# A change to a kernel

A Trainium2 kernel in Tile for eight cores. Each change is traced through the code before it is run; then its result is given, and at the end why.

## The inputs

From the reference program:

~~~python
kernel_name = 'mk_xattn_ffn_d1_seqx_r2_a729a8'
~~~

The reference program's inputs, by name, type and shape, before any split over the cores:

~~~text
x: bfloat16 [8, 1024, 512]
ctx_768: bfloat16 [8, 64, 384]
L0_xattn_Wq: bfloat16 [512, 512]
L0_xattn_bq: bfloat16 [512]
L0_xattn_Wk: bfloat16 [384, 512]
L0_xattn_bk: bfloat16 [512]
L0_xattn_Wv: bfloat16 [384, 512]
L0_xattn_bv: bfloat16 [512]
L0_xattn_Wo: bfloat16 [512, 512]
L0_xattn_bo: bfloat16 [512]
L0_ffn_W1: bfloat16 [512, 2048]
L0_ffn_b1: bfloat16 [2048]
L0_ffn_quantum_phases: bfloat16 [2048]
L0_ffn_quantum_weights_real: bfloat16 [2048]
L0_ffn_quantum_weights_imag: bfloat16 [2048]
L0_ffn_W2: bfloat16 [2048, 512]
L0_ffn_b2: bfloat16 [512]
~~~

## The kernel

This version passes the check below.

~~~python
import math
from contextlib import ExitStack
from concourse import mybir
from concourse.dve_ops import TENSOR_ADD_SAT
from concourse.libnrt import PhysicalAddress, get_dma_mask_from_physical, logical_to_physical_core_id
from concourse.masks import make_identity
F32, BF16, I32 = mybir.dt.float32, mybir.dt.bfloat16, mybir.dt.int32
ACT = mybir.ActivationFunctionType
ALU = mybir.AluOpType
ET = mybir.EngineType
TURN = 6.28318
A_TURN = 0.1 / (2 * math.pi)
BIG = 3.3895e38
P, D, S, NT, HD, DFF, KEYS, CC = 128, 512, 1024, 8, 32, 2048, 64, 384
COL = 0.00052
LAT_SAME, LAT_X, HOLD = 0.13, 0.18, 0.4
def input_shard_spec():
    b = ("core_a", "core_b", "hbm")
    return {"x": (b, None, None), "ctx_768": (b, None, None)}
class Buf:
    def __init__(self, make=None, tag=None):
        self.make, self.tag, self.writers, self.users, self.ap_ = make, tag, [], [], None
        self.left, self.end, self.live = 0, 0.0, False
    @property
    def ap(self):
        if self.ap_ is None:
            self.ap_ = self.make()
        return self.ap_
class Op:
    pass
class Planner:
    def __init__(self, caps):
        self.ops, self.caps = [], caps
    def op(self, eng, prio, fn, r=(), w=(), rw=(), after=(), table=None, lat=0.0):
        o = Op()
        o.eng, o.prio, o.fn, o.table, o.lat = eng, prio, fn, table, lat
        o.deps = list(after)
        for b in list(r) + list(rw):
            o.deps += b.writers
        for b in rw:
            o.deps += b.users
        o.bufs = list(dict.fromkeys(list(r) + list(w) + list(rw)))
        for b in o.bufs:
            b.users.append(o)
            b.left += 1
        for b in list(w) + list(rw):
            b.writers.append(o)
        o.deps = [d for d in dict.fromkeys(o.deps) if d is not o]
        o.done, o.i = None, len(self.ops)
        self.ops.append(o)
        return o
    def plan(self):
        free = {}
        table = "exp"
        slots = {t: [0.0] * n for t, n in self.caps.items()}
        kids, ready, left = {}, [], {}
        for o in self.ops:
            left[o] = len(o.deps)
            for d in o.deps:
                kids.setdefault(d, []).append(o)
            if not o.deps:
                ready.append(o)
        order = []
        def start(o, e):
            t = free.get(e, 0.0)
            for d in o.deps:
                t = max(t, d.done + d.lat + (LAT_SAME if d.on == e else LAT_X))
            need = {}
            for b in o.bufs:
                if b.tag and not b.live:
                    need[b.tag] = need.get(b.tag, 0) + 1
            for tag, n in need.items():
                if len(slots[tag]) < n:
                    return None
                t = max(t, sorted(slots[tag])[n - 1] + (LAT_X if sorted(slots[tag])[n - 1] else 0))
            return t
        while ready:
            cand = []
            for o in ready:
                best = None
                for e, dur in o.eng.items():
                    t = start(o, e)
                    if t is None:
                        continue
                    if o.table and o.table != table:
                        dur += 1.3
                    if best is None or t + dur < best[0]:
                        best = (t + dur, t, e)
                if best:
                    cand.append((best[1], o, best[2], best[0]))
            assert cand, "planner is stuck"
            t0, o0, e0, _ = min(cand, key=lambda c: (c[0], c[1].prio, c[1].i))
            t, o, e, end = min((c for c in cand if c[2] == e0 and c[0] <= t0 + 0.02), key=lambda c: (c[1].prio, c[1].i))
            hot = [c for c in cand if c[2] == e0 and c[1].prio <= o.prio - 4 and c[0] < t + HOLD * (end - t)]
            if hot:
                t, o, e, end = min(hot, key=lambda c: (c[0], c[1].prio, c[1].i))
            if o.table:
                table = o.table
            for b in o.bufs:
                if b.tag and not b.live:
                    slots[b.tag].sort()
                    slots[b.tag].pop(0)
                    b.live = True
            o.on, o.t, o.done = e, t, end
            free[e] = end
            order.append(o)
            ready.remove(o)
            for b in o.bufs:
                b.left -= 1
                b.end = max(b.end, end + o.lat)
                if b.tag and not b.left:
                    slots[b.tag].append(b.end)
            for k in kids.get(o, ()):
                left[k] -= 1
                if not left[k]:
                    ready.append(k)
        assert len(order) == len(self.ops)
        return sorted(order, key=lambda o: (o.t, o.i))
def kernel(tc, ins, outs):
    nc = tc.nc
    x, ctx, out = ins["x"], ins["ctx_768"], outs[0]
    g = lambda n: ins["L0_xattn_" + n]
    f = lambda n: ins["L0_ffn_" + n]
    pe, dve, act, pool = nc.tensor, nc.vector, nc.scalar, nc.gpsimd
    caps = {"ps": 8, "big": 4, "aT": 4, "fr": 3, "ki": 2, "sv": 3, "z": 2, "hn": 3, "on": 2, "h2": 2, "f1": 5, "sm": 8}
    pl = Planner(caps)
    with ExitStack() as es:
        con = es.enter_context(tc.sbuf_pool(name="con", bufs=1))
        work = es.enter_context(tc.sbuf_pool(name="work", bufs=2))
        ps = es.enter_context(tc.psum_pool(name="ps", bufs=8))
        def W(shape, dt, tag):
            return Buf(lambda: work.tile(shape, dt, name=tag, tag=tag, bufs=caps[tag]), tag)
        def PS(shape, dt=F32):
            return Buf(lambda: ps.tile(shape, dt, name="ps", tag="ps", bufs=8), "ps")
        def C(shape, dt, name):
            t = con.tile(shape, dt, name=name)
            b = Buf()
            b.ap_ = t
            return b
        def sub(ap):
            b = Buf()
            b.ap_ = ap
            return b
        def sub0():
            b = Buf()
            b.ap_ = True
            return b
        xs = con.tile([P, NT, D], BF16, name="xs")
        xv = x[0].rearrange("(t p) d -> p t d", p=P)
        ctxs, wq, wo = C([KEYS, CC], BF16, "ctxs"), C([P, 4, D], BF16, "wq"), C([P, 4, D], BF16, "wo")
        wkv = W([P, 2, 4, D], BF16, "big")
        wvB = sub0()
        w1, w2 = C([P, 4, DFF], BF16, "w1"), C([P, 16, D], BF16, "w2")
        prA, prB = C([8, P], BF16, "prA"), C([64, P], BF16, "prB")
        bvr, bob, b2b = C([1, D], BF16, "bvr"), C([P, D], BF16, "bob"), C([P, D], BF16, "b2b")
        xt = [sub(xs[:, t, :]) for t in range(NT)]
        ot = [sub(xs[:, t, :]) for t in range(NT)]
        recv = con.tile([P, 7, NT, D], BF16, name="recv")
        def load(q, arrive, fn, w):
            o = pl.op({q + "dma%d" % len(pl.ops): arrive}, -1, None, w=w)
            fn()
            return o
        kp = lambda ap: ap.rearrange("(k p) n -> p k n", p=P)
        row = lambda ap: ap.rearrange("(o c) -> o c", o=1)
        col = lambda ap: ap.rearrange("(r c) -> r c", c=P)
        sp = nc.sync
        load("sp", 2.7, lambda: sp.dma_start(out=xs[:, 0, :], in_=xv[:, 0, :]), xt[0:1])
        load("ac", 3.2, lambda: act.dma_start(out=xs[:, 1:4, :], in_=xv[:, 1:4, :]), xt[1:4])
        load("sp", 4.2, lambda: sp.dma_start(out=ctxs.ap[:], in_=ctx[0]), [ctxs])
        load("ac", 5.2, lambda: act.dma_start(out=wkv.ap[:, 0, 0:3, :], in_=kp(g("Wk")[:, :])), [wkv])
        load("sp", 5.2, lambda: sp.dma_start(out=prA.ap[0:4, :], in_=col(g("bq")[:])), [prA])
        load("ac", 7.0, lambda: act.dma_start(out=wq.ap[:], in_=kp(g("Wq")[:, :])), [wq])
        load("sp", 5.2, lambda: sp.dma_start(out=prA.ap[4:8, :], in_=col(g("bk")[:])), [prA])
        load("ac", 9.8, lambda: act.dma_start(out=wkv.ap[:, 1, 0:3, :], in_=kp(g("Wv")[:, :])), [wvB])
        load("sp", 8.5, lambda: sp.dma_start(out=xs[:, 4:8, :], in_=xv[:, 4:8, :]), xt[4:8])
        load("sp", 9.8, lambda: sp.dma_start(out=bvr.ap[:], in_=row(g("bv")[:])), [bvr])
        load("sp", 11.0, lambda: sp.dma_start(out=bob.ap[:], in_=g("bo")[:].partition_broadcast(P)), [bob])
        load("sp", 12.0, lambda: sp.dma_start(out=wo.ap[:], in_=kp(g("Wo")[:, :])), [wo])
        for r0, n in enumerate(("b1", "quantum_phases", "quantum_weights_real", "quantum_weights_imag")):
            load("sp", 13.5, lambda: sp.dma_start(out=prB.ap[16 * r0:16 * r0 + 16, :], in_=col(f(n)[:])), [prB])
        load("sp", 14.5, lambda: sp.dma_start(out=b2b.ap[:], in_=f("b2")[:].partition_broadcast(P)), [b2b])
        ident, ones, mhalf = C([P, P], BF16, "ident"), C([1, P], BF16, "ones"), C([P, 4], F32, "mhalf")
        vbd = C([P, 2, 4, 66], BF16, "vbd")
        dve.memset(mhalf.ap[:], -0.5)
        dve.memset(ones.ap[:], 1.0)
        dve.memset(vbd.ap[:], 0.0)
        for j in range(2):
            dve.memset(vbd.ap[j * KEYS:(j + 1) * KEYS, :, :, 33 * j + 32:33 * j + 33], 1.0)
        make_identity(nc, ident.ap[:])
        warm = PS([P, D])
        vflat = vbd.ap[:].rearrange("p a b c -> p (a b c)")
        def warmup(e):
            for _ in range(9):
                pe.matmul(warm.ap[:], lhsT=vflat[:, 0:P], rhs=vflat[:, 0:D], start=True, stop=True)
        pl.op({"PE": 4.0}, -1, warmup, w=[warm])
        def transposes(pr, src_ap, dst_ap, n, w, r_src, w_dst, engines=("ACT", "DVE"), part=P, xbar=False):
            if xbar:
                return pl.op({"SP": 1.16}, pr, lambda e: sp.dma_start_transpose(out=dst_ap(), in_=src_ap()[:]), r=[r_src], w=[w_dst], lat=1.5)
            pt = PS([P, 4, P], BF16)
            def tp(e):
                for k in range(n):
                    pe.transpose(pt.ap[:, k, 0:part] if part < P else pt.ap[:, k, :], src_ap()[:, k * P:(k + 1) * P], ident.ap[0:part, 0:part])
            pl.op({"PE": n * 0.07}, pr, tp, r=[r_src, ident], w=[pt])
            cost = {"ACT": 0.06 + n * P / 1200, "DVE": 0.07 + n * P / 1920}
            def ev(e):
                (act.copy if e == "ACT" else dve.tensor_copy)(dst_ap(), pt.ap[:, 0:n, 0:part])
            return pl.op({e: cost[e] for e in engines}, pr, ev, r=[pt], w=[w_dst])
        bqk = C([P, 8], F32, "bqk")
        ptA = PS([P, 4, P], BF16)
        pl.op({"PE": 0.07}, 0, lambda e: pe.transpose(ptA.ap[:, 0, 0:8], prA.ap[:, :], ident.ap[0:8, 0:8]), r=[prA, ident], w=[ptA])
        pl.op({"DVE": 0.1}, 0, lambda e: dve.tensor_copy(bqk.ap[:], ptA.ap[:, 0, 0:8]), r=[ptA], w=[bqk])
        bq, bk = bqk.ap[:, 0:4], bqk.ap[:, 4:8]
        ctxT = C([P, 3, P], BF16, "ctxT")
        kT = C([P, 4, KEYS], BF16, "kT")
        ptc = PS([P, 4, P], BF16)
        def tctx(e):
            for k in range(3):
                pe.transpose(ptc.ap[:, k, 0:KEYS], ctxs.ap[:, k * P:(k + 1) * P], ident.ap[0:KEYS, 0:KEYS])
        pl.op({"PE": 0.2}, 5, tctx, r=[ctxs, ident], w=[ptc])
        for h in range(2):
            def ev(e, h=h):
                (act.copy if e == "ACT" else dve.tensor_copy)(ctxT.ap[:, :, h * KEYS:(h + 1) * KEYS], ptc.ap[:, 0:3, 0:KEYS])
            pl.op({"ACT": 0.22, "DVE": 0.17}, 5, ev, r=[ptc], w=[ctxT])
        for m in range(4):
            pk = PS([P, D])
            def mm(e, m=m, pk=pk):
                for k in range(3):
                    pe.matmul(pk.ap[:, 0:KEYS], lhsT=wkv.ap[:, 0, k, m * P:(m + 1) * P], rhs=ctxT.ap[:, k, 0:KEYS], start=k == 0, stop=k == 2)
            pl.op({"PE": 0.2}, 5, mm, r=[wkv, ctxT], w=[pk])
            def ev(e, m=m, pk=pk):
                if e == "ACT":
                    act.activation(kT.ap[:, m, :], pk.ap[:, 0:KEYS], ACT.Identity, bias=bk[:, m:m + 1], scale=1.0)
                else:
                    dve.tensor_scalar(out=kT.ap[:, m, :], in0=pk.ap[:, 0:KEYS], scalar1=bk[:, m:m + 1], scalar2=None, op0=ALU.add)
            pl.op({"ACT": 0.2, "DVE": 0.19}, 5, ev, r=[pk, bqk], w=[kT])
        pv = PS([P, D])
        def mmv(e):
            for k in range(3):
                pe.matmul(pv.ap[:], lhsT=ctxT.ap[:, k, :], rhs=wkv.ap[:, 1, k, :], start=k == 0, stop=False)
            pe.matmul(pv.ap[:], lhsT=ones.ap[:], rhs=bvr.ap[:], start=False, stop=True)
        pl.op({"PE": 4 * 512 * COL}, 5, mmv, r=[wkv, wvB, ctxT, bvr, ones], w=[pv])
        for j in range(2):
            for m2 in range(2):
                def ev(e, j=j, m2=m2):
                    pr = slice(j * KEYS, (j + 1) * KEYS)
                    c0 = (2 * m2 + j) * P
                    (act.copy if e == "ACT" else dve.tensor_copy)(vbd.ap[pr, m2, :, 33 * j:33 * j + 32], pv.ap[pr, c0:c0 + P].rearrange("p (r d) -> p r d", d=HD))
                pl.op({"ACT": 0.18, "DVE": 0.2}, 5, ev, r=[pv], w=[vbd])
        def stats(pr, srcs, eng_src):
            n = len(srcs)
            sm = W([P, 32], F32, "sm")
            st = lambda i: sm.ap[:, 6 * i:6 * i + 6]
            mv = lambda i: sm.ap[:, 12 + 2 * i:14 + 2 * i]
            b1_ = []
            for i, (b, ap) in enumerate(srcs):
                pl.op({"DVE": 0.61}, pr, lambda e, i=i, ap=ap: dve.bn_stats(out=st(i), in_=ap()), r=[b], w=[sm])
            for i, (b, ap) in enumerate(srcs):
                pl.op({"DVE": 0.08}, pr, lambda e, i=i: dve.bn_aggr(out=mv(i), in_=st(i)), rw=[sm])
            pl.op({"DVE": 0.075}, pr, lambda e: dve.tensor_scalar(out=sm.ap[:, 16:16 + n], in0=sm.ap[:, 13:13 + 2 * n:2] if n > 1 else sm.ap[:, 13:14], scalar1=1e-5, scalar2=None, op0=ALU.add), rw=[sm])
            pl.op({"Pool": 0.5 if n == 1 else 0.67}, pr, lambda e: pool.tensor_tensor(out=sm.ap[:, 20:20 + n], in0=sm.ap[:, 16:16 + n], in1=mhalf.ap[:, 0:n], op=ALU.pow), rw=[sm])
            pl.op({"DVE": 0.08}, pr, lambda e: dve.scalar_tensor_tensor(out=sm.ap[:, 24:24 + n], in0=sm.ap[:, 12:12 + 2 * n:2] if n > 1 else sm.ap[:, 12:13], scalar=-1.0, in1=sm.ap[:, 20:20 + n], op0=ALU.mult, op1=ALU.mult), rw=[sm])
            return sm, lambda i: sm.ap[:, 20 + i:21 + i], lambda i: sm.ap[:, 24 + i:25 + i]
        def scale(e, dst, src, rstd, nmr):
            if e == "ACT":
                act.activation(dst, src, ACT.Identity, bias=nmr, scale=rstd)
                return
            (dve if e == "DVE" else pool).tensor_scalar(out=dst, in0=src, scalar1=rstd, scalar2=nmr, op0=ALU.mult, op1=ALU.add)
        xb = con.tile([P, NT, D], F32, name="xb")
        xbB = [sub(xb[:, t, :]) for t in range(NT)]
        pTt = [W([P, 2, 4, D], BF16, "big") for _ in range(2)]
        qTt = [W([P, 4, D], BF16, "aT") for _ in range(2)]
        hTt = [W([P, 4, D], BF16, "aT") for _ in range(2)]
        exps = []
        def attn1(c, lo, n, pr):
            hT, qT, pT = hTt[c], qTt[c], pTt[c]
            cs = slice(lo, lo + n)
            hTg, qTg = [], []
            step = 1 if c == 0 else 2
            for t0 in range(c * 4 + lo // P, c * 4 + (lo + n) // P, step):
                sm, rstd, nmr = stats(pr, [(xt[t0 + i], lambda i=i, t0=t0: xs[:, t0 + i, :]) for i in range(step)], None)
                for i in range(step):
                    t = t0 + i
                    hn = W([P, D], BF16, "hn")
                    pl.op({"DVE": 0.33} if c == 0 else {"DVE": 0.33, "Pool": 0.75}, pr, lambda e, t=t, i=i, hn=hn, rstd=rstd, nmr=nmr: scale(e, hn.ap[:], xs[:, t, :], rstd(i), nmr(i)), r=[xt[t], sm], w=[hn])
                    k0 = (t - 4 * c) * P
                    hTg.append(transposes(pr, lambda hn=hn: hn.ap, lambda k0=k0: hT.ap[:, :, k0:k0 + P], 4, None, hn, hT, xbar=c == 1))
            for m in range(4):
                pq = PS([P, D])
                def mm(e, m=m, pq=pq):
                    for k in range(4):
                        pe.matmul(pq.ap[:, 0:n], lhsT=wq.ap[:, k, m * P:(m + 1) * P], rhs=hT.ap[:, k, cs], start=k == 0, stop=k == 3)
                o = pl.op({"PE": 4 * n * COL}, pr, mm, r=[wq], w=[pq], after=hTg)
                o.bufs.append(hT); hT.users.append(o); hT.left += 1
                def ev(e, m=m, pq=pq):
                    if e == "ACT":
                        act.activation(qT.ap[:, m, cs], pq.ap[:, 0:n], ACT.Identity, bias=bq[:, m:m + 1], scale=1.0)
                    else:
                        dve.tensor_scalar(out=qT.ap[:, m, cs], in0=pq.ap[:, 0:n], scalar1=bq[:, m:m + 1], scalar2=None, op0=ALU.add)
                qTg.append(pl.op({"ACT": 0.145 + n / 1200, "DVE": 0.13 + n / 960}, pr, ev, r=[pq, bqk], w=[qT]))
            res = []
            for m2 in range(2):
                sc = [PS([P, D]) for _ in range(4)]
                def mm(e, m2=m2, sc=sc):
                    for j in range(2):
                        m = 2 * m2 + j
                        for r in range(4):
                            rr = slice(32 * r, 32 * r + 32)
                            pe.matmul(sc[r].ap[j * KEYS:(j + 1) * KEYS, 0:n], lhsT=kT.ap[rr, m, :], rhs=qT.ap[rr, m, cs], start=True, stop=True)
                o = pl.op({"PE": 0.15 + 2 * n * COL}, pr, mm, r=[kT], w=sc, after=qTg[2 * m2:2 * m2 + 2])
                o.bufs.append(qT); qT.users.append(o); qT.left += 1
                for r in range(4):
                    e_ = pl.op({"ACT": 0.05 + n / 1200}, pr, lambda e, m2=m2, r=r, s=sc[r]: act.activation(pT.ap[:, m2, r, cs], s.ap[:, 0:n], ACT.Exp, scale=HD ** -0.5),
                               r=[sc[r]], w=[pT], table="exp")
                    exps.append(e_)
                    res.append(e_)
            return res, hTg
        h2Tt = [C([P, 4, D], BF16, "h2T%d" % c) for c in range(2)]
        oTt = [W([P, 4, D], BF16, "aT") for _ in range(2)]
        def attn2(c, i, ready, pr):
            t, ts = c * 4 + i, slice(i * P, (i + 1) * P)
            by_pe = c == 1
            pT, oT = pTt[c], oTt[c]
            on = W([P, 2, 2, 4, HD], BF16, "on")
            sm = W([P, 32], F32, "sm")
            rc = lambda m2: sm.ap[:, 8 * m2:8 * m2 + 8].rearrange("p (r j) -> p r j", j=2)
            for m2 in range(2):
                po = PS([P, 4, 2, 33])
                def mm(e, m2=m2, po=po):
                    for r in range(4):
                        pe.matmul(po.ap[:, r, :, :], lhsT=pT.ap[:, m2, r, ts], rhs=vbd.ap[:, m2, r, :], start=True, stop=True)
                o = pl.op({"PE": 0.16}, pr, mm, r=[vbd], w=[po], after=ready[4 * m2:4 * m2 + 4])
                o.bufs.append(pT); pT.users.append(o); pT.left += 1
                a = pl.op({"DVE": 0.12}, pr, lambda e, m2=m2, po=po: dve.reciprocal(rc(m2), po.ap[:, :, :, 32]), r=[po], w=[sm])
                pl.op({"DVE": 0.34}, pr, lambda e, m2=m2, po=po: dve.tensor_tensor(
                    out=on.ap[:, m2, :, :, :].rearrange("p j r d -> p r j d"), in0=po.ap[:, :, :, 0:32],
                    in1=rc(m2).unsqueeze(3).to_broadcast([P, 4, 2, HD]), op=ALU.mult), r=[po, sm], w=[on], after=[a])
            tp = transposes(pr, lambda: on.ap[:].rearrange("p a b c d -> p (a b c d)"), lambda: oT.ap[:, :, ts], 4, None, on, oT, xbar=c == 1)
            pa = PS([P, D])
            def mm(e):
                for k in range(4):
                    pe.matmul(pa.ap[:], lhsT=oT.ap[:, k, ts], rhs=wo.ap[:, k, :], start=k == 0, stop=k == 3 and not by_pe)
                if by_pe:
                    pe.matmul(pa.ap[:], lhsT=ident.ap[:], rhs=xs[:, t, :], start=False, stop=False)
                    pe.matmul(pa.ap[:], lhsT=ident.ap[:], rhs=bob.ap[:], start=False, stop=True)
            o = pl.op({"PE": (6 if by_pe else 4) * D * COL}, pr, mm, r=[wo, xt[t], bob] if by_pe else [wo], w=[pa], after=[tp])
            o.bufs.append(oT); oT.users.append(o); oT.left += 1
            if by_pe:
                pl.op({"ACT": 0.48}, pr, lambda e: act.copy(xb[:, t, :], pa.ap[:]), r=[pa], w=[xbB[t]])
            else:
                pl.op({"Pool": 1.11}, pr - 1, lambda e: pool.tensor_tensor(out=xb[:, t, :], in0=xs[:, t, :], in1=bob.ap[:], op=ALU.add), r=[bob, xt[t]], w=[xbB[t]])
                pl.op({"DVE": 0.61}, pr, lambda e: dve.tensor_tensor(out=xb[:, t, :], in0=pa.ap[:], in1=xb[:, t, :], op=ALU.add), r=[pa], rw=[xbB[t]])
            sm2, rstd, nmr = stats(pr, [(pa, lambda: pa.ap[:])] if by_pe else [(xbB[t], lambda: xb[:, t, :])], None)
            h2 = W([P, D], BF16, "h2")
            pl.op({"DVE": 0.46, "ACT": 0.71}, pr, lambda e: scale(e, h2.ap[:], xb[:, t, :], rstd(0), nmr(0)), r=[xbB[t], sm2], w=[h2])
            return transposes(pr, lambda: h2.ap, lambda: h2Tt[c].ap[:, :, ts], 4, None, h2, h2Tt[c], xbar=c == 1)
        prT = C([P, 64], F32, "prT")
        phb = C([P, 8, 16], F32, "phb")
        ti = C([P, 16], I32, "ti")
        ptB = PS([P, 4, P], BF16)
        fb, fs, cq = phb.ap[:, 0, :], phb.ap[:, 1, :], phb.ap[:, 2, :]
        b1 = prT.ap[:, 0:16]
        def phases():
            pl.op({"PE": 0.07}, 25, lambda e: pe.transpose(ptB.ap[:, 0, 0:64], prB.ap[:, :], ident.ap[0:64, 0:64]), r=[prB, ident], w=[ptB])
            pl.op({"DVE": 0.14}, 25, lambda e: dve.tensor_copy(prT.ap[:], ptB.ap[:, 0, 0:64]), r=[ptB], w=[prT])
            th, wre, wim = (prT.ap[:, 16 * i:16 * i + 16] for i in (1, 2, 3))
            tt, tq, sn, cs = (phb.ap[:, i, :] for i in (3, 4, 5, 6))
            def angles(e):
                for dst, ph in ((tt, 0.0), (tq, 0.25)):
                    dve.tensor_scalar(out=ti.ap[:], in0=th, scalar1=1.0 / (2 * math.pi), scalar2=ph, op0=ALU.mult, op1=ALU.add)
                    dve.scalar_tensor_tensor(out=dst, in0=th, scalar=1.0 / (2 * math.pi), in1=ti.ap[:], op0=ALU.mult, op1=ALU.subtract)
                dve.tensor_scalar(out=tq, in0=tq, scalar1=0.25, scalar2=None, op0=ALU.add)
                dve.scalar_tensor_tensor(out=fb, in0=b1, scalar=A_TURN, in1=tt, op0=ALU.mult, op1=ALU.add)
                dve.tensor_scalar(out=fs, in0=fb, scalar1=TURN, scalar2=None, op0=ALU.mult)
            def sines(e):
                act.activation(sn, tt, ACT.Sin, scale=TURN)
                act.activation(cs, tq, ACT.Sin, scale=TURN)
            def weights(e):
                dve.tensor_mul(cs, cs, wre)
                dve.tensor_mul(sn, sn, wim)
                dve.tensor_add(cs, cs, sn)
                dve.scalar_tensor_tensor(out=cq, in0=cs, scalar=0.1, in1=wim, op0=ALU.mult, op1=ALU.mult)
            pl.op({"DVE": 1.2}, 25, angles, r=[prT], w=[phb])
            o = pl.op({"ACT": 0.25}, 25, sines, rw=[phb], after=exps, table="sin")
            pl.op({"DVE": 0.7}, 25, weights, r=[prT], rw=[phb])
            return o
        def ffn1(c, pr, h2ops, first):
            acts = [W([P, 8, D], BF16, "big") for _ in range(2)]
            done = []
            for k in range(16):
                ph = Buf(lambda: ps.tile([P, D], F32, name="ps", tag="ps", bufs=8), "ps")
                lim = Buf(None, "f1")
                ki, fr, sv, z = W([P, D], I32, "ki"), W([P, D], F32, "fr"), W([P, D], BF16, "sv"), W([P, D], BF16, "z")
                ac = acts[k // 8]
                def mm(e, k=k, ph=ph):
                    for kk in range(4):
                        pe.matmul(ph.ap[:], lhsT=w1.ap[:, kk, k * P:(k + 1) * P], rhs=h2Tt[c].ap[:, kk, :], start=kk == 0, stop=kk == 3)
                pl.op({"PE": 4 * D * COL}, pr + k * 0.1, mm, r=[w1], w=[ph, lim], after=h2ops)
                def ki_(e, k=k, ph=ph, ki=ki):
                    if e == "ACT":
                        act.activation(ki.ap[:], ph.ap[:], ACT.Identity, bias=fb[:, k:k + 1], scale=A_TURN)
                    else:
                        dve.tensor_scalar(out=ki.ap[:], in0=ph.ap[:], scalar1=A_TURN, scalar2=fb[:, k:k + 1], op0=ALU.mult, op1=ALU.add)
                pl.op({"ACT": 0.572}, pr + k * 0.1, ki_, r=[ph, phb], w=[ki])
                pl.op({"DVE": 0.602}, pr + k * 0.1, lambda e, ph=ph, ki=ki, fr=fr: dve.scalar_tensor_tensor(
                    out=fr.ap[:], in0=ph.ap[:], scalar=A_TURN, in1=ki.ap[:], op0=ALU.mult, op1=ALU.subtract), r=[ph, ki], w=[fr])
                pl.op({"ACT": 0.614}, pr + k * 0.1, lambda e, k=k, fr=fr, sv=sv: act.activation(
                    sv.ap[:], fr.ap[:], ACT.Sin, bias=fs[:, k:k + 1], scale=TURN), r=[fr, phb], w=[sv], table="sin", after=[first])
                pl.op({"Pool": 0.745}, pr + k * 0.1, lambda e, k=k, sv=sv, z=z: pool.tensor_scalar(
                    out=z.ap[:], in0=sv.ap[:], scalar1=cq[:, k:k + 1], scalar2=b1[:, k:k + 1], op0=ALU.mult, op1=ALU.add), r=[sv, phb], w=[z])
                done.append(pl.op({"DVE": 0.602}, pr + k * 0.1, lambda e, k=k, z=z, ph=ph, ac=ac: dve.custom_op(
                    TENSOR_ADD_SAT, out=ac.ap[:, k % 8, :], in0=z.ap[:], in1=ph.ap[:], s0=BIG, s1=0.0), r=[z, ph, lim], w=[ac]))
            return acts, done
        def add_b2(c, after, engs):
            for t in range(4 * c, 4 * c + 4):
                pl.op(engs, 35, lambda e, t=t: (dve if e == "DVE" else pool).tensor_tensor(out=xb[:, t, :], in0=xb[:, t, :], in1=b2b.ap[:], op=ALU.add), r=[b2b], rw=[xbB[t]], after=after)
        PIECES = [(t, 0, D) for t in range(NT - 1)] + [(NT - 1, 0, D // 2), (NT - 1, D // 2, D)]
        def ffn2(c, pr, acts, done):
            for t, lo, hi in PIECES:
                i = t - 4 * c
                if not 0 <= i < 4:
                    continue
                po = PS([P, D])
                for q in range(4):
                    def mm(e, q=q, po=po, i=i, lo=lo, hi=hi):
                        for k in range(4 * q, 4 * q + 4):
                            pe.matmul(po.ap[:, 0:hi - lo], lhsT=acts[k // 8].ap[:, k % 8, i * P:(i + 1) * P], rhs=w2.ap[:, k, lo:hi], start=k == 0, stop=k == 15)
                    o = pl.op({"PE": 4 * (hi - lo) * COL}, pr + i, mm, r=[w2], w=[po], after=done[4 * q:4 * q + 4])
                    b = acts[q // 2]
                    o.bufs.append(b); b.users.append(o); b.left += 1
                pl.op({"DVE": 0.07 + (hi - lo) / 960}, pr + i, lambda e, po=po, t=t, lo=lo, hi=hi: dve.tensor_tensor(
                    out=xs[:, t, lo:hi], in0=po.ap[:, 0:hi - lo], in1=xb[:, t, lo:hi], op=ALU.add), r=[po, xbB[t]], w=[ot[t]])
        def send(cc, k):
            t, lo, hi = PIECES[k]
            for arm in tc.SwitchCoreId([ET.Pool, ET.SP], n=128):
                rank = arm.logical % 8
                base = arm.logical - rank
                dst = logical_to_physical_core_id(base, arm.node_id_4)
                dpa = PhysicalAddress.from_phys(dst, arm.node_id_4)
                if rank:
                    cc.remote_dma(recv[:, rank - 1, t, lo:hi], xs[:, t, lo:hi], remote_sem=cc.sems[k], pid=dpa.pnc, routing_id=dpa.rid,
                                  dma_engine_mask=get_dma_mask_from_physical(arm.pa.phys, dst))
                else:
                    if k == 0:
                        cc.wait_entry_barrier(synchronizes=[recv[:]])
                    inc = 0
                    for r in range(1, 8):
                        src = logical_to_physical_core_id(base + r, arm.node_id_4)
                        inc += bin(get_dma_mask_from_physical(src, dst)).count("1")
                    nc.sync.dma_start(out=out[0, t * P:(t + 1) * P, lo:hi], in_=xs[:, t, lo:hi])
                    cc.wait_inc(cc.sems[k], inc, acquire=[recv[:, :, t, lo:hi]])
                    nc.sync.dma_start(out=out[1:8, t * P:(t + 1) * P, lo:hi].rearrange("b p d -> p b d"), in_=recv[:, :, t, lo:hi])
        def wload(w_, src, n, after):
            for h in range(2):
                pl.op({"SP": 0.57}, 15, lambda e, h=h: sp.dma_start(out=w_.ap[:, n * h:n * h + n, :], in_=kp(f(src)[n * h * P:n * (h + 1) * P, :])), w=[w_], after=after, lat=6.5)
        rA = [attn1(0, 0, 256, 1)[0], attn1(0, 256, 256, 2)[0]]
        rB, hTB = attn1(1, 0, 512, 10)
        wload(w1, "W1", 2, hTB)
        first = phases()
        hA = [attn2(0, i, rA[i // 2], 3 + 0.5 * i) for i in range(4)]
        aA, dA = ffn1(0, 20, hA, first)
        hB = [attn2(1, i, rB, 12 + 0.5 * i) for i in range(4)]
        wload(w2, "W2", 8, hB)
        aB, dB = ffn1(1, 30, hB, first)
        add_b2(0, dA[12:13], {"Pool": 1.11})
        add_b2(1, dB[14:15], {"Pool": 1.11})
        ffn2(0, 40, aA, dA)
        ffn2(1, 50, aB, dB)
        order = pl.plan()
        print("planned", max(o.done for o in order))
        last = max(i for i, o in enumerate(order) if o.on == "SP")
        with tc.manual_schedule(engines={ET.PE, ET.DVE, ET.Activation, ET.Pool, ET.SP}):
            for o in order[:last + 1]:
                if o.fn is not None:
                    o.fn(o.on)
            with tc.collective(replica_groups=[list(range(8))], shared_outs=[recv[:]], sems=len(PIECES)) as cc:
                for o in order[last + 1:]:
                    o.fn(o.on)
                for k in range(len(PIECES)):
                    send(cc, k)
~~~

## The check

Each version is built for the chip and then run in the instruction-level simulator with its race detector on. The run must end, and the outputs must be finite and agree with the reference within bounds. A version can fail by a data race, a semaphore race, a deadlock, NaN or inf, wrong values, a read of memory that it has not written, or a refusal by the build. The simulator fills memory that was never written with NaN and refuses most reads of bytes that still belong to an earlier tile. Tile gives a tile its slot at its first write; tiles of one tag take their slots in the order in which the code first writes them, while other ready work may be reordered; a deadlock over slots is found when the kernel is built.

## Change 1, to the kernel above

~~~diff
--- before.py
+++ after.py
@@ -31,9 +31,9 @@
 class Planner:
     def __init__(self, caps):
         self.ops, self.caps = [], caps
-    def op(self, eng, prio, fn, r=(), w=(), rw=(), after=(), table=None, lat=0.0):
+    def op(self, eng, prio, fn, r=(), w=(), rw=(), after=(), table=None, lat=0.0, also=()):
         o = Op()
-        o.eng, o.prio, o.fn, o.table, o.lat = eng, prio, fn, table, lat
+        o.eng, o.prio, o.fn, o.table, o.lat, o.also = eng, prio, fn, table, lat, also
         o.deps = list(after)
         for b in list(r) + list(rw):
             o.deps += b.writers
@@ -62,7 +62,7 @@
                 ready.append(o)
         order = []
         def start(o, e):
-            t = free.get(e, 0.0)
+            t = max([free.get(x, 0.0) for x in (e,) + o.also])
             for d in o.deps:
                 t = max(t, d.done + d.lat + (LAT_SAME if d.on == e else LAT_X))
             need = {}
@@ -102,7 +102,8 @@
                     slots[b.tag].pop(0)
                     b.live = True
             o.on, o.t, o.done = e, t, end
-            free[e] = end
+            for x in (e,) + o.also:
+                free[x] = end
             order.append(o)
             ready.remove(o)
             for b in o.bufs:
@@ -316,13 +317,14 @@
             return res, hTg
         h2Tt = [C([P, 4, D], BF16, "h2T%d" % c) for c in range(2)]
         oTt = [W([P, 4, D], BF16, "aT") for _ in range(2)]
-        def attn2(c, i, ready, pr):
+        rall = con.tile([P, NT, 2, 4, 2], F32, name="rall")
+        rB_ = [sub(rall[:, t]) for t in range(NT)]
+        onecol = C([P, 1], BF16, "onecol")
+        dve.memset(onecol.ap[:], 1.0)
+        def values(c, i, ready, pr):
             t, ts = c * 4 + i, slice(i * P, (i + 1) * P)
-            by_pe = c == 1
             pT, oT = pTt[c], oTt[c]
             on = W([P, 2, 2, 4, HD], BF16, "on")
-            sm = W([P, 32], F32, "sm")
-            rc = lambda m2: sm.ap[:, 8 * m2:8 * m2 + 8].rearrange("p (r j) -> p r j", j=2)
             for m2 in range(2):
                 po = PS([P, 4, 2, 33])
                 def mm(e, m2=m2, po=po):
@@ -330,11 +332,75 @@
                         pe.matmul(po.ap[:, r, :, :], lhsT=pT.ap[:, m2, r, ts], rhs=vbd.ap[:, m2, r, :], start=True, stop=True)
                 o = pl.op({"PE": 0.16}, pr, mm, r=[vbd], w=[po], after=ready[4 * m2:4 * m2 + 4])
                 o.bufs.append(pT); pT.users.append(o); pT.left += 1
-                a = pl.op({"DVE": 0.12}, pr, lambda e, m2=m2, po=po: dve.reciprocal(rc(m2), po.ap[:, :, :, 32]), r=[po], w=[sm])
+                a = pl.op({"DVE": 0.12}, pr, lambda e, m2=m2, po=po: dve.reciprocal(rall[:, t, m2], po.ap[:, :, :, 32]), r=[po], w=[rB_[t]])
                 pl.op({"DVE": 0.34}, pr, lambda e, m2=m2, po=po: dve.tensor_tensor(
                     out=on.ap[:, m2, :, :, :].rearrange("p j r d -> p r j d"), in0=po.ap[:, :, :, 0:32],
-                    in1=rc(m2).unsqueeze(3).to_broadcast([P, 4, 2, HD]), op=ALU.mult), r=[po, sm], w=[on], after=[a])
-            tp = transposes(pr, lambda: on.ap[:].rearrange("p a b c d -> p (a b c d)"), lambda: oT.ap[:, :, ts], 4, None, on, oT, xbar=c == 1)
+                    in1=rall[:, t, m2].unsqueeze(3).to_broadcast([P, 4, 2, HD]), op=ALU.mult), r=[po], w=[on], after=[a])
+            return transposes(pr, lambda: on.ap[:].rearrange("p a b c d -> p (a b c d)"), lambda: oT.ap[:, :, ts], 4, None, on, oT, xbar=c == 1)
+        def exact(c):
+            pT, oT, qT = pTt[c].ap, oTt[c].ap, qTt[c].ap
+            for i in range(4):
+                ts = slice(i * P, (i + 1) * P)
+                sc = [ps.tile([P, D], F32, name="ps", tag="ps", bufs=8) for _ in range(4)]
+                for m in range(4):
+                    for r in range(4):
+                        rr = slice(32 * r, 32 * r + 32)
+                        pe.matmul(sc[r][:, m * KEYS:(m + 1) * KEYS], lhsT=qT[rr, m, ts], rhs=kT.ap[rr, m, :], start=True, stop=True)
+                for r in range(4):
+                    s_ = work.tile([P, D], F32, name="fr", tag="fr", bufs=caps["fr"])
+                    ex = work.tile([P, D], BF16, name="sv", tag="sv", bufs=caps["sv"])
+                    sm = work.tile([P, 32], F32, name="sm", tag="sm", bufs=caps["sm"])
+                    n = 4 * KEYS
+                    s3 = s_[:, 0:n].rearrange("p (h k) -> p h k", k=KEYS)
+                    dve.tensor_scalar(out=s_[:, 0:n], in0=sc[r][:, 0:n], scalar1=HD ** -0.5, scalar2=10000.0, op0=ALU.mult, op1=ALU.min)
+                    dve.tensor_scalar(out=s_[:, 0:n], in0=s_[:, 0:n], scalar1=-10000.0, scalar2=None, op0=ALU.max)
+                    dve.tensor_reduce(out=sm[:, 0:4], in_=s3, axis=mybir.AxisListType.X, op=ALU.max)
+                    dve.tensor_tensor(out=s3, in0=s3, in1=sm[:, 0:4].unsqueeze(2).to_broadcast([P, 4, KEYS]), op=ALU.subtract)
+                    act.activation(ex[:, 0:n], s_[:, 0:n], ACT.Exp)
+                    pt = ps.tile([P, 4, P], BF16, name="ps", tag="ps", bufs=8)
+                    for m2 in range(2):
+                        pe.transpose(pt[:, m2, :], ex[:, m2 * P:(m2 + 1) * P], ident.ap[:])
+                    dve.tensor_copy(pT[:, :, r, ts], pt[:, 0:2, :])
+                on = work.tile([P, 2, 2, 4, HD], BF16, name="on", tag="on", bufs=caps["on"])
+                sm = work.tile([P, 32], F32, name="sm", tag="sm", bufs=caps["sm"])
+                for m2 in range(2):
+                    po = ps.tile([P, 4, 2, 33], F32, name="ps", tag="ps", bufs=8)
+                    for r in range(4):
+                        pe.matmul(po[:, r, :, :], lhsT=pT[:, m2, r, ts], rhs=vbd.ap[:, m2, r, :], start=True, stop=True)
+                    rc = sm[:, 8 * m2:8 * m2 + 8].rearrange("p (r j) -> p r j", j=2)
+                    dve.reciprocal(rc, po[:, :, :, 32])
+                    dve.tensor_tensor(out=on[:, m2, :, :, :].rearrange("p j r d -> p r j d"), in0=po[:, :, :, 0:32],
+                                      in1=rc.unsqueeze(3).to_broadcast([P, 4, 2, HD]), op=ALU.mult)
+                pt = ps.tile([P, 4, P], BF16, name="ps", tag="ps", bufs=8)
+                o2 = on[:].rearrange("p a b c d -> p (a b c d)")
+                for k in range(4):
+                    pe.transpose(pt[:, k, :], o2[:, k * P:(k + 1) * P], ident.ap[:])
+                dve.tensor_copy(oT[:, :, ts], pt[:])
+            if c == 1:
+                act.activation(ti_f.ap[:], mhalf.ap[:, 0:1], ACT.Sin)
+        ti_f = C([P, 1], F32, "ti_f")
+        FORCE = False
+        def guard(c, tps, pr):
+            gs = C([P, 4], F32, "gs%d" % c)
+            gb = C([P, 1], BF16, "gb%d" % c)
+            gi = C([1, 1], I32, "gi%d" % c)
+            rows = rall[:, 4 * c:4 * c + 4].rearrange("p t a b c -> p (t a b c)")
+            pg = PS([P, D])
+            pl.op({"DVE": 0.14}, pr, lambda e: dve.tensor_reduce(out=gs.ap[:, 0:1], in_=rows, axis=mybir.AxisListType.X, op=ALU.min), r=rB_[4 * c:4 * c + 4], w=[gs])
+            pl.op({"DVE": 0.14}, pr, lambda e: dve.tensor_reduce(out=gs.ap[:, 1:2], in_=rows, axis=mybir.AxisListType.X, op=ALU.max), r=rB_[4 * c:4 * c + 4], w=[gs])
+            pl.op({"DVE": 0.08}, pr, lambda e: dve.tensor_scalar(out=gs.ap[:, 2:3], in0=gs.ap[:, 0:1], scalar1=1e-30, scalar2=None, op0=ALU.is_ge), rw=[gs])
+            pl.op({"DVE": 0.08}, pr, lambda e: dve.scalar_tensor_tensor(out=gb.ap[:], in0=gs.ap[:, 1:2], scalar=1e30, in1=gs.ap[:, 2:3], op0=ALU.is_le, op1=ALU.mult), r=[gs], w=[gb])
+            pl.op({"PE": 0.05}, pr, lambda e: pe.matmul(pg.ap[0:1, 0:1], lhsT=gb.ap[:], rhs=onecol.ap[:], start=True, stop=True), r=[gb], w=[pg])
+            pl.op({"DVE": 0.08}, pr, lambda e: dve.tensor_copy(gi.ap[:], pg.ap[0:1, 0:1]), r=[pg], w=[gi])
+            def branch(e):
+                good = nc.values_load(gi.ap[0:1, 0:1], engines=[ET.PE, ET.DVE, ET.Activation], min_val=0, max_val=P)
+                with tc.If(good < (P + 1 if FORCE else P), preferred_fallthrough_block=False):
+                    exact(c)
+            return pl.op({"PE": 0.4}, pr, branch, r=[gi], after=tps, lat=0.0, also=("DVE", "ACT"))
+        def attn2(c, i, tp, pr):
+            t, ts = c * 4 + i, slice(i * P, (i + 1) * P)
+            by_pe = c == 1
+            oT = oTt[c]
             pa = PS([P, D])
             def mm(e):
                 for k in range(4):
@@ -456,9 +522,13 @@
         rB, hTB = attn1(1, 0, 512, 10)
         wload(w1, "W1", 2, hTB)
         first = phases()
-        hA = [attn2(0, i, rA[i // 2], 3 + 0.5 * i) for i in range(4)]
+        vA = [values(0, i, rA[i // 2], 3 + 0.5 * i) for i in range(4)]
+        iA = guard(0, vA, 5)
+        hA = [attn2(0, i, iA, 5.5 + 0.5 * i) for i in range(4)]
         aA, dA = ffn1(0, 20, hA, first)
-        hB = [attn2(1, i, rB, 12 + 0.5 * i) for i in range(4)]
+        vB = [values(1, i, rB, 12 + 0.5 * i) for i in range(4)]
+        iB = guard(1, vB, 13)
+        hB = [attn2(1, i, iB, 14 + 0.5 * i) for i in range(4)]
         wload(w2, "W2", 8, hB)
         aB, dB = ffn1(1, 30, hB, first)
         add_b2(0, dA[12:13], {"Pool": 1.11})
~~~

### Trace

1. The diff, hunk by hunk.
 - `Planner.op` gains `also=()`. `start` takes the maximum of `free` over `(e,) + o.also`, and the commit sets `free` for all of them.
 - `attn2` is split. `values` does the value matmuls, the division and the transposes. Reciprocals now go to `rall` [128, 8, 2, 4, 2] F32 instead of an `sm` tile, and `onecol` is a new constant.
 - `exact(c)` is a plain function. It allocates from tags `ps`, `fr`, `sv`, `sm` and `on`, reads `qT`, and rewrites `pT` and `oT`.
 - `guard` reduces `rall`, counts good rows by a matmul into `pg`, loads the count into registers and opens `tc.If` around `exact`.
 - The new `attn2` starts at the projection, after the guard. The driver becomes `values`, `guard`, `attn2` for each chunk.

2. Space. `rall` is 8·16·4 = 512 bytes per partition, and `gs`, `gb`, `gi`, `onecol` and `ti_f` are a few bytes each. `exact` reuses existing tags with shapes no larger than before. Growth is small.

3. Are the names written before they are read? `rall[:, t, m2]` is written by the reciprocal and read by the multiply, which has `after=[a]`. For c=0, `rows` covers t=0..3, that is 64 values, and `r=rB_[0:4]` carries both writers of each tile. `onecol` is memset to 1.0 before the plan. `ti_f` is assigned below the `def exact` but before `exact` is called at emission. Every one of these reads finds its writer.

4. Is the test itself right? Reciprocals of ordinary sums lie between 1e-30 and 1e30, so `is_ge` gives 1 and `is_le` times 1 gives 1. The matmul sums 128 ones into `pg[0:1, 0:1]`, which is exactly 128, and `gi` becomes 128. `good < 128` is false, so on normal inputs the branch is skipped. The result then equals the earlier arithmetic. DVE reads PSUM and writes SBUF here, which is legal, and GpSimd touches no PSUM.

5. Do the matmuls in `exact` break a PSUM rule? For r=0..3, `sc[r]` is one bank per row tile, and m=0..3 write columns 64m..64m+63 of it. The Trainium skill's PSUM page says two row tiles must not write one bank at the same time; each row tile has its own bank here. `lhsT=qT[rr, m, ts]` is 32×128 and `rhs=kT[rr, m, :]` is 32×64, giving [128, 64]. After the transpose, partitions are (j, key), which matches `pT[:, m2, r, ts]` and the layout of `vbd`. The shapes hold.

6. Does `qT` still hold its data when `exact` reads it? Tag `aT` has 4 slots for six tiles: hT0, qT0, hT1, qT1, oT0 and oT1. oT0 and oT1 are written by `values`, while the real readers of `qT0` and `qT1` now extend into the branches. The planner does not know this, since `branch` only lists `r=[gi]`. Tile does see the reads. hT0 and hT1 end with the query matmuls, so two slots come free for later tiles of the tag without touching qT. If slots instead went in rotation, oT1 would follow qT0, whose last read is in branch 0, and `values(1)` at priority 12 waits for chunk 1's exps. No cycle is forced here.

7. What does the planner know about the branch's own tiles? `branch` is an op with `bufs` = [gi] only. The slot count in `start` (`if b.tag and not b.live`) sees none of the tiles inside `exact`. Yet the trace writes them at that place in the engine order. One pass of i writes four `sc` tiles, all live together, since all 16 matmuls come before the first DVE read. Then r=0 needs `pt` while `sc[1]`, `sc[2]` and `sc[3]` are still to be read; `sc[0]` has had its last read by then and can be released. The peak is therefore four `ps` slots, perhaps five before that release. At least four of the eight must be free or freeable without any PE, DVE or ACT instruction that stands after the If.

8. Who holds `ps` at guard 1? `ffn1(0)` holds one bank `ph` per k from its matmul to its last DVE add, through ACT, DVE, ACT, Pool and DVE, with `lim` allowing f1 = 5 at once. PE needs 1.06 per k, while DVE needs 1.2 and ACT about 1.19, so PE runs ahead until the limit of 5.

9. Does `ffn1(0)` overlap guard 1? Guard 1 waits for `vB`. The four transposes go through the SP queue at 1.16 each with lat 1.5, and DVE spends about 0.92 per tile before them. Guard 0 needs only chunk 0, so `hA` and `w1` can be ready during that stretch, and PE has little else to do. Priority 20 work fills idle engines, so up to five `ph` can be written before the branch with their DVE adds planned after it. That leaves 8 − 5 = 3 slots against a need of four.

10. Does anything release those banks? The adds are on DVE, which `manual_schedule` orders behind the If, and nothing inside an If interleaves with outside work. The fourth `sc` tile would wait for a `ph` whose release waits for DVE to leave the If. A skipped branch at run time does not help, as slots are assigned at build.

11. Guard 0 has a like exposure. Chunk 1's score tiles come four per `m2`, are filled by PE in 0.68, and are drained by ACT at 0.48 each. The branch at priority 5 beats priority 10 exps on a tie, so several `sc` can straddle it. `fr` (3 slots) can straddle guard 1 as well, since ACT reads it. The `sv` reader is Pool, which the branch does not stop.

12. Weighing. The arithmetic, the bank use and the new constants close. The unreserved `ps` slots inside the If do not: nothing printed keeps four banks free at either branch, and the f1 limit lets five straddle the second. The exact count depends on planned times not fully computed here, so a pass remains possible. The forecast is a slot cycle found at build.

Verdict before the run: it deadlocks (chance of passing: 35 in 100).

### Result

The version deadlocked.

~~~text
concourse.bass_interp.DeadlockException: Deadlock detected!
Tile ps_1194 (needed by I-1193, BassTileConditionalBlock from kernel.py::397) is waiting for a slot of tag 'ps' (without tag= or offset=, a tile's tag is its name) of pool 'ps' (bufs=8); only 4 of that tag's slots are held (by ps_1098, ps_1121, ps_1131, ps_1165), but this control-flow block can't start until as many are free as its body uses.
If the tiles on a line above must be live at the same time, raise bufs= for their tag or give some of them another tag.
Core 0, ins I-1555, InstCustomDveAnt from kernel.py::476 deadlocked waiting for instruction I-1193, BassTileConditionalBlock from kernel.py::397 to start in instruction I-1555
Core 0, ins I-1557, InstActivation from kernel.py::472 deadlocked waiting for instruction I-1527, InstActivation from kernel.py::359 to start in instruction I-1557
Core 0, ins I-1557, InstActivation from kernel.py::472 deadlocked waiting for instruction I-1193, BassTileConditionalBlock from kernel.py::397 to start in instruction I-1557
Core 0, ins I-1559, InstMatmult from kernel.py::407 deadlocked waiting for instruction I-1283, InstTensorCopy from kernel.py::378 to complete in instruction I-1559
Core 0, ins I-1559, InstMatmult from kernel.py::407 deadlocked waiting for instruction I-1193, BassTileConditionalBlock from kernel.py::397 to start in instruction I-1559
Core 0, ins I-1559, InstMatmult from kernel.py::407 deadlocked waiting for instruction I-1549, InstMatmult from kernel.py::377 to start in instruction I-1559
Core 0, ins I-1560, InstMatmult from kernel.py::407 deadlocked waiting for instruction I-1283, InstTensorCopy from kernel.py::378 to complete in instruction I-1560
Core 0, ins I-1560, InstMatmult from kernel.py::407 deadlocked waiting for instruction I-1559, InstMatmult from kernel.py::407 to start in instruction I-1560
[cut]
~~~

## Trying a fix

Steps 7 to 10 found it. `ps_1194` is wanted by block I-1193, likely guard 1; `ps_1098`, `ps_1121`, `ps_1131` and `ps_1165` hold four of 8 slots. Four free do not suffice, so `branch` must reserve every slot of its body's five tags.

~~~diff
--- before.py
+++ after.py
@@ -397,5 +397,6 @@
                 with tc.If(good < (P + 1 if FORCE else P), preferred_fallthrough_block=False):
                     exact(c)
-            return pl.op({"PE": 0.4}, pr, branch, r=[gi], after=tps, lat=0.0, also=("DVE", "ACT"))
+            held = [Buf(None, tag) for tag in ("ps", "fr", "sv", "sm", "on") for _ in range(caps[tag])]
+            return pl.op({"PE": 0.4}, pr, branch, r=[gi], w=held, after=tps, lat=0.0, also=("DVE", "ACT"))
         def attn2(c, i, tp, pr):
             t, ts = c * 4 + i, slice(i * P, (i + 1) * P)
~~~

The planner now starts a branch only when all slots of `ps`, `fr`, `sv`, `sm` and `on` are released, and PE, DVE and ACT, the first writers of those tags, stay blocked through it. No SBUF is added. Branch 1 may slip behind `ffn1(0)`, which needs nothing from it. Remaining risks are the already tight SBUF total, the changed order and a fault in the conditional body hidden so far; a pass is likelier than not. Chance of passing: 77 in 100.

The patched version passed the check.

The run confirms that reserving at `branch` cures the build deadlock; the patched version was not run on a chip. "must reserve every slot" is unproven: the need exceeds four `ps` slots, but neither eight nor the other four tags was tested alone, so some order may be surplus. It gives up overlap of live tiles in five tags with the branch. `branch` still does not list `pT` and `qT`, so the planner ends their lives before the branch that uses them. If the inputs were ordinary, the branch was skipped (step 4), and the pass then does not vouch for the values that `exact` computes.

## Why change 1 failed

The rule comes from the message: a conditional block "can't start until as many are free as its body uses". The slots for the tiles allocated inside the body must be free together at its start, not one by one as its tiles are written. How the builder counts the body's use is not printed.

Before the change no tile was allocated inside an If, and each `ps` tile in the plan was a `Buf` that `start` counted, so no block had to wait for slots. The change let the planner place work that frees `ps` slots, such as the `TENSOR_ADD_SAT` add that ends the life of a `ph` bank, behind a block that needs them to start.

On a chip. The build stops while the instructions are being ordered, so no program exists and nothing reaches a chip.

The trace in hindsight. The forecast of a deadlock was right, and step 7 decided it: the planner sees none of the tiles in `exact`.

Step 7's "At least four of the eight must be free" sets the need too low, since four were free and the block still could not start. Its "perhaps five" is neither shown nor excluded. Step 9's "leaves 8 − 5 = 3 slots against a need of four" fails with it; the message has four held. Step 10's "The fourth `sc` tile would wait" is wrong: the whole block waits to start.

Step 9's overlap rested on planned times that were not fully computed, but the message agrees with it: a `TENSOR_ADD_SAT` add of `ffn1` waits for the block to start. The result settles step 12's doubt whether slots are short. Step 11's `fr` doubt stays open; the patched version reserves that tag too.

To carry over. When a planned kernel gains an If whose body allocates pool tiles, check that the planner reserves the slots the body uses before the block starts, since work that frees slots may be ordered behind it.
